# A change to a kernel

A Trainium2 kernel in raw Bass. Each change is traced through the code before it is run; then its result is given, and at the end why.

## The inputs

From the reference program:

~~~python
kernel_name = 'mk_gnn_resnorm_d4_gnn_r32_dc1c43'
~~~

The reference program's inputs, by name, type and shape:

~~~text
x: float32 [3125, 32]
src: int32 [53125]
dst: int32 [53125]
edge_attr_2: float32 [53125, 2]
L0_gnn_W_gat: float32 [32, 128]
L0_gnn_attn_l: float32 [4, 32]
L0_gnn_attn_r: float32 [4, 32]
L0_gnn_W_ih: float32 [96, 128]
L0_gnn_W_hh: float32 [96, 32]
L0_gnn_b_ih: float32 [96]
L0_gnn_b_hh: float32 [96]
L1_gnn_lambda_max: float32 [1]
L1_gnn_cheb_W: float32 [96, 32]
L1_gnn_cheb_b: float32 [32]
L1_gnn_src_W: float32 [32, 32]
L1_gnn_src_b: float32 [32]
L1_gnn_dst_W: float32 [32, 32]
L1_gnn_dst_b: float32 [32]
L1_gnn_attn: float32 [1, 32]
L2_gnn_weight: float32 [4, 4, 32, 32]
L3_gnn_beta: float32 [1]
~~~

## The kernel

This version passes the check below. Parts that the changes do not touch are left out, as marked.

~~~python
from contextlib import ExitStack
import concourse.bass as bass
from concourse import mybir
F32 = mybir.dt.float32
I32 = mybir.dt.int32
BF16 = mybir.dt.bfloat16
F16 = mybir.dt.float16
U16 = mybir.dt.uint16
ALU = mybir.AluOpType
ACT = mybir.ActivationFunctionType
X_AXIS = mybir.AxisListType.X
BIG = 1.0e30
# ... lines 13 to 16 left out
class Count:
# ... lines 18 to 21 left out
    def up(self, k=1):
        self.n += k
        return self.at()
    def at(self, ahead=0):
        if self.reg is None:
            return self.n + ahead
        return self.reg * self.per + (self.n + ahead)
# ... lines 29 to 34 left out
def gnn_kernel(nc, x, src, dst, edge_attr, W_gat, attn_l, attn_r, W_ih, W_hh, b_ih, b_hh,
# ... lines 36 to 39 left out
    P = 128
    NP = 125
    J = N // NP
    T = E // NP
    L = 25
    CH = T // L
    TURNS = (CH - 5) // 2
    HG = D + 1
# ... lines 48 to 54 left out
    YROW = CELLS * CELLS * CORNERS * D
    assert K2 * D == 512 and KU == KV == 4 and L == J and H * D == P
    assert N == NP * J and E == NP * T and T == CH * L and CH == 2 * TURNS + 5
# ... lines 58 to 67 left out
    LS = 5
    SLOTS = L // LS
    BLOCKS = J // LS
    PE_COLS = {"gat": 12, "cheb0": 14, "cheb1": 14, "gatv2": 14, "agnn": 14}
    PE_MOST = max(PE_COLS.values())
    LEAD = {name: min(PE_COLS[name], L - PE_COLS[name]) for name in ("gat", "gatv2", "agnn")}
    LOTS = 5
    PICKS = 5
    assert J == LOTS * PICKS and all(n % 2 == 0 and n <= 16 for n in PE_COLS.values())
    PAD = 4
    ROUND = float(1 << 23)
    SLOT = 16
    with ExitStack() as ctx:
        def sb(name, shape, dt=F32):
            return ctx.enter_context(nc.sbuf_tensor(name, shape, dt))
        def sem(name):
            return ctx.enter_context(nc.semaphore(name))
# ... lines 85 to 91 left out
        srcT_dram = dram("srcT_dram", (T, NP), F16)
# ... lines 93 to 160 left out
        src16 = sb("src16", [P, 2, PE_MOST * NP + PAD], F16)
# ... lines 162 to 177 left out
        ps = ctx.enter_context(nc.psum_tensor("ps", [P, 8, 512], F32))
# ... lines 179 to 186 left out
        starts32_cleared = sem("starts32_cleared")
        vec_done = sem("vec_done")
        vec_for_pe = sem("vec_for_pe")
        pe_for_vec = sem("pe_for_vec")
        group_in_psum = sem("group_in_psum")
        group_copied = sem("group_copied")
        vec_for_act = sem("vec_for_act")
        act_for_vec = sem("act_for_vec")
        vec_for_sync = sem("vec_for_sync")
        vec_for_pool = sem("vec_for_pool")
        cells_made = sem("cells_made")
        products_stored = [sem("products_stored0"), sem("products_stored1")]
        table_stored = sem("table_stored")
        dst_rows_in = [sem(f"dst_rows_in{i}") for i in range(5)]
        scattered = sem("scattered")
        first_in = sem("first_in")
        edges_in = [sem("edges_in0"), sem("edges_in1"), sem("edges_in2")]
        local_in = sem("local_in")
        agg_in = [sem(f"agg_in{m}") for m in range(J // LS)]
        block_ready = sem("block_ready")
        src_loaded = sem("src_loaded")
        rows_in = [sem("rows_in0"), sem("rows_in1")]
        srcT_made = sem("srcT_made")
        srcT_turned = sem("srcT_turned")
        srcT_ready = sem("srcT_ready")
        srcT_stored = sem("srcT_stored")
        src16_in = [sem("src16_in0"), sem("src16_in1")]
        source_hots_ready = sem("source_hots_ready")
        last_hot_ready = sem("last_hot_ready")
        last_hot_begun = sem("last_hot_begun")
        rows_gathered = sem("rows_gathered")
        half_taken = sem("half_taken")
        rows_filled = sem("rows_filled")
        nodes16_made = sem("nodes16_made")
        rows_used = sem("rows_used")
        keep_ready = sem("keep_ready")
        chunk_scanned = sem("chunk_scanned")
        rows_turned = sem("rows_turned")
        rows_flipped = sem("rows_flipped")
        scan_stored = [sem("scan_stored0"), sem("scan_stored1")]
        slot_in = [sem(f"slot_in{c}") for c in range(SLOTS)]
        slot_used = sem("slot_used")
        slot_picked = sem("slot_picked")
        slot_summed = sem("slot_summed")
        high_made = sem("high_made")
        out_stored = sem("out_stored")
        src_grid = src.rearrange("(p t) -> p t", t=T)
        dst_grid = dst.rearrange("(p t) -> p t", t=T)
        def nodes(a):
            return a.rearrange("(p j) c -> p (j c)", j=J)
        def chunks(eng, counts, step, between=None):
            before = [c.n for c, per in counts]
            step(0, 0, 0)
            step(1, 1, L)
            if between:
                between()
            counts = [(c, c.n - n if per is None else per) for (c, per), n in zip(counts, before)]
            with eng.Fori(0, TURNS) as turn:
# ... lines 245 to 250 left out
            for k in range(CH - 3, CH):
                step(k, k % 2, k * L)
        PASSES = {
            "gat": (tab0_dram, W0, scan0_dram, C0, H),
            "cheb0": (tab_cheb_dram[0], D, scanD_dram, D, 0),
            "cheb1": (tab_cheb_dram[1], D, scanD_dram, D, 0),
# ... lines 257 to 259 left out
        ORDER = list(PASSES)
# ... lines 261 to 267 left out
        def source_hots(name):
            if name == "gat":
                lots = [flat2(agg), flat2(aggn), flat2(work), flat2(work2)]
            elif name in ("cheb0", "cheb1"):
# ... lines 272 to 274 left out
            n = PE_COLS[name] * NP + PAD
# ... lines 276 to 279 left out
        def lead_columns(name, half):
            n = LEAD[name]
            cut = PE_COLS[name] // 4 * 2
            return range(cut, n) if half else range(0, cut)
        def row_gathers(name, k):
            return range(LEAD[name] if k == 0 and name in LEAD else 0, L - PE_COLS[name])
        def half_columns(name, half):
            n = PE_COLS[name]
            cut = n // 4 * 2
            return range(cut, n) if half else range(0, cut)
        def weights_ps(b, heads):
            bank, at = (6, 256 * b) if heads > 1 else (7, 425 + L * b)
            return ps[0:NP, bank, at:at + heads * L].rearrange("p (h t) -> p h t", t=L)
        att_ps = ps[0:NP, 7, 425 + 2 * L:425 + 2 * L + D]
        def scan_views(name):
            C = max(PASSES[name][4], 0) * HG or D
# ... lines 296 to 300 left out
        at = 2 * LS * YROW
        basis = edges_d[0:NP, at:at + T * CORNERS].rearrange("p (t k) -> p t k", k=CORNERS)
# ... lines 303 to 308 left out
        def lay(t, at, count):
            return [t.bitcast(BF16)[0:NP, at + i * NA:at + i * NA + N] for i in range(count)]
# ... lines 311 to 315 left out
        assert 2 * SLOTS * LS * CORNERS * D + LS * NA <= 2 * at
        with nc.Block() as block:
            @block.sync
            def _(sp):
                vec_sync, scanned = Count(), Count()
                lambda_max_row = lambda_max.partition_broadcast(NP)
                sp.dma_start(dst_i[:, :], dst_grid).then_inc(graph_loaded, SLOT)
                sp.dma_start(src_f[:, :].bitcast(I32), src_grid).then_inc(weights_loaded, SLOT)
                sp.dma_start(X[:, :, :].rearrange("p j c -> p (j c)"), nodes(x)).then_inc(x_loaded, SLOT)
                for t, a in [
                    (w_gat[:, :], W_gat),
                    (att_lr[:, 0, :], attn_l.rearrange("h f -> (h f)").partition_broadcast(D)),
                    (att_lr[:, 1, :], attn_r.rearrange("h f -> (h f)").partition_broadcast(D)),
# ... lines 329 to 338 left out
                    (att1[:, :], attn.rearrange("h f -> (h f)").partition_broadcast(NP)),
                    (scal[:, 0:1], lambda_max_row),
                    (scal[:, 1:2], beta.partition_broadcast(NP)),
                    (attr[0:NP, :, :].rearrange("p t c -> p (t c)"), edge_attr.rearrange("(p t) c -> p (t c)", t=T)),
                ]:
                    if a is lambda_max_row:
                        sp.wait_ge(tails_cleared, 1)
                        sp.dma_start(src_i[0:NP, :], src_grid).then_inc(src_loaded, SLOT)
                    sp.dma_start(t, a).then_inc(weights_loaded, SLOT)
                for u in range(KU):
                    sp.dma_start(w_spl[:, u * KV:(u + 1) * KV, :], weight[u].rearrange("v f o -> f v o"))\
                        .then_inc(weights_loaded, SLOT)
                sp.wait_ge(scan_cleared, 1)
                sp.dma_start(starts4_dram.rearrange("(p t) c -> p (t c)", t=T), scan[:, 0, 0:T * H])\
                    .then_inc(starts4_cleared, SLOT)
                def store_table(a, t):
                    sp.wait_ge(vec_for_sync, vec_sync.up())
                    sp.dma_start(nodes(a), t).then_inc(table_stored, SLOT)
                def load_edges(a, width, lots):
                    sp.wait_ge(scattered, lots * SLOT)
                    flat = a.rearrange("(p t) c -> p (t c)", t=T)
                    for i, (t0, t1) in enumerate(FILLS):
                        sp.dma_start(edges_d[:, t0 * width:t1 * width], flat[:, t0 * width:t1 * width])\
                            .then_inc(edges_in[i], SLOT)
                def clear_starts():
                    sp.wait_ge(dst_rows_in[J // LS - 1], LS * SLOT)
                    whole = scan[:, :, :].rearrange("p b c -> p (b c)")
                    flat = starts32_dram.rearrange("(p t) c -> p (t c)", t=T)
# ... lines 367 to 392 stand in the diff
                        sp.wait_ge(rows_turned, scanned.up())
# ... lines 394 to 401 stand in the diff
                           between)
                    store(1, (CH - 2) * L)
                    store(0, (CH - 1) * L)
                tabf = tab[:, :, :].rearrange("p j c -> p (j c)")
                scatf = scat[:, :, :].rearrange("p j c -> p (j c)")
                sp.wait_ge(srcT_ready, 1)
                TP = T // 5
                sp.dma_start(srcT_dram.rearrange("(i t) p -> t i p", t=TP),
                             src16[0:TP, 0, 0:5 * NP].rearrange("t (i p) -> t i p", i=5)).then_inc(srcT_stored, SLOT)
# ... lines 411 to 418 stand in the diff
                store_table(tab_fdst_dram, scatf[:, :])
                run_pass("gatv2", lambda: load_edges(starts32_dram, D, 2 * J + 3))
                tile_at, n = {}, 6 * len(GROUPS)
                for what, g in SPLINE_ORDER:
                    n += what == "transpose"
                    for j in GROUPS[g] if what == "product" else []:
                        n += 1
                        tile_at[j] = n
                for g in range(J // LS):
                    sp.wait_ge(group_copied, tile_at[(g + 1) * LS - 1])
                    sp.dma_start(tab_y_dram.rearrange("(p j r) c -> p j (r c)", j=J, r=CELLS * CELLS)
                                 [:, g * LS:(g + 1) * LS, :], staged[:, g % 2, :, :])\
                        .then_inc(products_stored[g % 2], SLOT)
                store_table(tab_x3_dram, tabf[:, 0:J * HG])
                store_table(tab_xn_dram, scatf[:, :])
                run_pass("agnn", lambda: load_edges(starts32_dram, D, 3 * J + 4))
                for j in range(0, J, LS):
                    sp.wait_ge(vec_for_sync, vec_sync.up())
                    sp.dma_start(nodes(out)[:, j * D:(j + LS) * D], X[:, j:j + LS, :].rearrange("p j c -> p (j c)"))\
                        .then_inc(out_stored, SLOT)
                sp.wait_ge(out_stored, SLOT * (J // LS))
                for b in range(2):
                    sp.wait_ge(scan_stored[b], len(ORDER) * SLOT * ((CH + 1 - b) // 2))
                sp.wait_ge(table_stored, 7 * SLOT)
                sp.wait_ge(scattered, (3 * J + len(ORDER)) * SLOT)
            @block.gpsimd
            def _(pool):
# ... lines 446 to 468 left out
                for i, (t, value) in enumerate((
                                 (w_agg[:, :], 0.0), (w_gatBD[:, :], 0.0), (w_x[:, :], 0.0),
                                 (smallT[D:D + 1, :], 1.0), (scat[:, :, :], 0.0), (mended[:, :], 0.0),
                                 (src16[:, :, :], 0.0))):
# ... lines 473 to 475 left out
                def gather(o, table, index, s):
                    pool.indirect_dma_start(o, None, table, bass.IndirectOffsetOnAxis(index, 0)).then_inc(s, SLOT)
                def scatter(table, index, rows_, last):
                    pool.indirect_dma_start(table, bass.IndirectOffsetOnAxis(index, 0), rows_, None,
# ... lines 480 to 484 left out
                def run_pass(name):
                    table, width, scan_dram, C, heads = PASSES[name]
                    n = ORDER.index(name)
                    for k in range(CH):
# ... lines 489 to 494 left out
                    for b in range(2):
                        pool.wait_ge(scan_stored[b], stored[b].up(SLOT * ((CH + 1 - b) // 2)))
# ... lines 497 to 499 left out
                    pool.wait_ge(scattered, put.at())
# ... lines 501 to 513 left out
                for name in ("cheb0", "cheb1"):
# ... lines 515 to 526 left out
                for n in range(CH * SLOTS):
                    if n >= SLOTS:
                        pool.wait_ge(slot_used, n - SLOTS + 1)
                    for t in range(LS):
                        gather(slots[:, n % SLOTS, t * CORNERS * D:(t + 1) * CORNERS * D], tab_y_dram,
                               cell_i[:, n * LS + t:n * LS + t + 1], slot_in[n % SLOTS])
                pool.wait_ge(vec_for_sync, 7)
                scatter_starts(starts32_dram, D)
                pool.wait_ge(table_stored, tables.up(2 * SLOT))
                gather(first_row[:, 0:D], tab_xn_dram, first_i[:, 0:1], first_in)
                run_pass("agnn")
            @block.tensor
            def _(pe):
                operand, group, copied = Count(), Count(), Count()
                def in_groups(product, groups=GROUPS):
                    for tiles in groups:
                        n = group.n
                        if n >= 2:
                            pe.wait_ge(group_copied, n - 1)
                        for a, j in enumerate(tiles):
                            ins = product(ps[:, n % 2, :], a, j)
                        ins.then_inc(group_in_psum, 1)
                        group.up()
                def all_copied():
                    pe.wait_ge(group_copied, group.n)
                def tile_T(t, j):
                    return t[:, j * NP:(j + 1) * NP]
                hots_n, halves = Count(), Count()
                def gather_rows(name):
                    w = GATHERED[name]
                    hots_, parts_ = source_hots(name), table_parts(name)
                    def step(k, b, t0, columns=half_columns):
                        pe.wait_ge(last_hot_ready, hots_n.up())
                        for half in range(2):
                            halves.up()
                            if halves.n > 2 or k >= 2:
                                pe.wait_ge(half_taken, halves.at(-2))
                            for i in columns(name, half):
                                for lot in range(LOTS):
                                    for part in range(3):
                                        at = lot * PICKS * w
                                        ins = pe.matmul(columns_ps[:, i, 0:PICKS * w],
                                                        hots_[b][lot][:, i * NP:i * NP + P],
                                                        parts_[:, part, at:at + PICKS * w],
                                                        start=(lot == 0 and part == 0),
                                                        stop=(lot == LOTS - 1 and part == 2))
                            ins.then_inc(rows_gathered, 1)
                    if name in LEAD:
                        step(0, 1, 0, lead_columns)
                    chunks(pe, [(hots_n, 2), (halves, 4)], step)
                def mend(name):
                    table, width, scan_dram, C, heads = PASSES[name]
                    gather_rows(name)
                    if heads == 0:
                        pe.wait_ge(rows_turned, (ORDER.index(name) + 1) * CH)
                        pe.matmul(ps[0:NP, 6, 0:C], carry_qp[:, :], scan[0:NP, 0, (L - 1) * C:L * C],
                                  start=True, stop=True).then_inc(pe_for_vec, 1)
                        return
                    pe.wait_ge(vec_for_pe, operand.up())
                    for h in range(heads):
# ... lines 587 to 595 left out
                    for h in range(heads):
                        at = (L - 1) * C + h * HG
                        ins = pe.matmul(ps[0:NP, 6, h * HG:(h + 1) * HG], crossT[:, h, :],
                                        scan[0:NP, 0, at:at + HG], start=True, stop=True)
                    ins.then_inc(pe_for_vec, 1)
                def sum_into_sources():
# ... lines 602 to 613 left out
                    with pe.Fori(0, CH - 2) as turn:
                        picked_n.enter(turn, SLOTS)
                        turn_of(False, False)
                    picked_n.leave(CH - 2)
# ... lines 618 to 660 left out
                mend("cheb0")
                mend("cheb1")
# ... lines 663 to 692 left out
            def _(act):
# ... lines 694 to 709 left out
                def last_hot(k, b, name):
                    if k >= CH:
                        return
                    hot = source_hots(name)[b][LOTS - 1]
                    act.wait_ge(source_hots_ready, dve_hots.up())
                    nc.scalar.activation(hot, src16[0:NP, b, 0:PE_COLS[name] * NP + PAD], ACT.Square,
                                         bias=last_lot_neg[:, 0:1]).then_inc(last_hot_begun, 1)
                    act.wait_ge(last_hot_begun, last_hots.up())
                    nc.scalar.activation(hot, hot, ACT.Relu, bias=1.0, scale=-1.0).then_inc(last_hot_ready, 1)
                def turn_rows(k, b, C, z):
                    act.wait_ge(chunk_scanned, scanned.up())
                    if stored[b].n or k >= 2:
                        act.wait_ge(scan_stored[b], stored[b].at())
# ... lines 723 to 726 left out
                def softmax_pass(name):
                    table, width, scan_dram, C, heads = PASSES[name]
                    z, keep, n = scan_views(name)
                    for k, b in ((0, 1), (0, 0), (1, 1)):
                        last_hot(k, b, name)
                    taken.up(2)
                    def step(k, b, t0):
                        if row_gathers(name, k):
                            act.wait_ge(rows_in[b], gathered[b].up(SLOT * len(row_gathers(name, k))))
                        act.wait_ge(half_taken, taken.up(2))
                        r = rows[0:NP, b, 0:L * width].rearrange("p (t w) -> p t w", w=width)
                        at = (heads - 1) * HG
                        nc.scalar.activation(z[b][:, at:at + D, :], r[:, :, 0:D].rearrange("p t f -> p f t"),
                                             ACT.Copy).then_inc(rows_flipped, 1)
                        act.wait_ge(vec_for_act, arg.up())
                        nc.scalar.activation(weights_ps(b, heads), rw[:, b, 1, 0:heads, :], ACT.Exp)
                        nc.scalar.activation(rw[:, b, 0, 0:heads, :], rw[:, b, 0, 0:heads, :], ACT.Exp)\
                            .then_inc(act_for_vec, 1)
                        act.wait_ge(act_for_vec, value.up())
                        nc.scalar.activation(
                            keep.rearrange("p (h g) t -> p h g t", g=HG)[:, :, :, 1:L],
                            rw[:, b, 0, 0:heads, 1:L].unsqueeze(2).broadcast_to([NP, heads, HG, L - 1]),
                            ACT.Copy).then_inc(keep_ready, 1)
                        last_hot(k + 2, b, name)
                        to, of, maxima = turn_rows(k, b, C, z[b])
                        nc.scalar.activation(maxima, mrun[:, b, 0:heads, 1:L + 1].rearrange("p h t -> p t h"),
                                             ACT.Copy)
                        nc.scalar.activation(to, of, ACT.Copy).then_inc(rows_turned, 1)
                    per = SLOT * (L - PE_COLS[name])
# ... lines 756 to 765 stand in the diff
                        taken.up(2)
                        nc.scalar.activation(z[b], rows[0:NP, b, 0:L * D].rearrange("p (t c) -> p c t", c=D),
                                             ACT.Copy).then_inc(rows_used, 1)
                        act.wait_ge(vec_for_act, arg.up())
                        nc.scalar.activation(keep[:, :, 1:L],
                                             samec[:, b, 1:L].unsqueeze(1).broadcast_to([NP, D, L - 1]),
                                             ACT.Copy).then_inc(act_for_vec, 1)
                        value.up()
                        last_hot(k + 2, b, name)
                        to, of, _ = turn_rows(k, b, D, z[b])
                        nc.scalar.activation(to, of, ACT.Copy).then_inc(rows_turned, 1)
                    chunks(act, [(arg, 2), (value, 2), (scanned, 2), (stored[0], SLOT), (stored[1], SLOT),
                                 (gathered[0], None), (gathered[1], None), (filled, 2), (taken, 4), (dve_hots, 2), (last_hots, 2)], step)
                def layer_norm():
                    apply(ACT.Sqrt, nodew[:, 7, :])
                copy_groups(lambda tiles: smallT[0:D, columns(tiles)], lambda bank, n: bank[0:D, 0:n * NP])
# ... lines 782 to 787 stand in the diff
                    copy_groups(lambda tiles: aggn[:, tiles[0]:tiles[-1] + 1, :].rearrange("p j c -> p (j c)"),
                                lambda bank, n: bank[0:NP, 0:n * P], groups=[group_])
                act.wait_ge(group_copied, group.n)
                nc.scalar.activation(aggn[:, :, 0:2 * D], aggn[:, :, 0:2 * D], ACT.Sigmoid).then_inc(act_for_vec, 1)
                value.up()
                apply(ACT.Tanh, work[:, :, :])
# ... lines 794 to 799 stand in the diff
                                groups=[group_])
                    copy_groups(lambda tiles: smallT[0:D, columns(tiles)], lambda bank, n: bank[0:D, 0:n * NP],
                                ACT.Relu, [group_])
                    copy_groups(lambda tiles: aggn[:, tiles[0]:tiles[-1] + 1, 0:2 * D],
                                lambda bank, n: bank[0:NP, 0:n * 2 * D].rearrange("p (j c) -> p j c", j=n),
                                groups=[group_])
                softmax_pass("gatv2")
                blocks_n = 0
                for what, g in SPLINE_ORDER:
                    tiles = GROUPS[g]
                    if what == "transpose":
                        while blocks_n < min(tiles[-1] // LS + 2, J // LS):
                            apply(ACT.Sqrt, nodew[:, 7, blocks_n * LS:(blocks_n + 1) * LS])
                            blocks_n += 1
                        copy_groups(lambda tiles: smallT[0:D, columns(tiles)], lambda bank, n: bank[0:D, 0:n * NP],
                                    groups=[tiles])
                        continue
                    for j in tiles:
                        lot = j // LS
                        if lot >= 2 and j % LS == 0:
                            act.wait_ge(products_stored[lot % 2], SLOT * (lot // 2))
                        made_ = ps[0:NP, group.n % 2, :].rearrange("p (u v c) -> p v u c", u=KU, v=KV)
                        to = staged[0:NP, lot % 2, j % LS, :].rearrange("p (v u a b c) -> p v u a b c", v=CELLS, u=CELLS,
                                                                   a=2, b=2)
                        act.wait_ge(group_in_psum, group.up())
                        for a in range(2):
# ... lines 826 to 836 left out
                with act.Fori(0, CH - 1) as turn:
                    slots_n.enter(turn, SLOTS)
                    high_parts()
                slots_n.leave(CH - 1)
# ... lines 841 to 847 left out
            def _(vec):
# ... lines 849 to 863 left out
                def start_hots(k, b, name):
                    making.update(lot=0 if k < CH else LOTS - 1, b=b, hots=source_hots(name)[b],
                                  n=PE_COLS[name] * NP + PAD)
                    if k < CH:
                        vec.wait_ge(src16_in[b], src16_n[b].up(SLOT))
                def more_hots(count=1):
                    for lot in range(making["lot"], min(making["lot"] + count, LOTS - 1)):
                        ins = vec.tensor_scalar(making["hots"][lot], src16[0:NP, making["b"], 0:making["n"]],
# ... lines 872 to 875 left out
                def make_picks(k, b, t0, name):
                    n = PE_COLS[name]
                    if k < CH:
                        vec.tensor_scalar(picks[:, b, :, 0:n], pick_of[:, :, bass.ds(t0 + L - n, n)], 1.0, None,
                                          ALU.mult).then_inc(vec_done, 1)
                        settle()
                def take_half(k, b, half, name, columns=half_columns, first=None, to_b=None):
                    if k >= CH:
                        return
                    width, w, n = PASSES[name][1], GATHERED[name], PE_COLS[name]
# ... lines 886 to 900 left out
                def settle():
                    more_hots()
                    vec.wait_ge(vec_done, own.up())
# ... lines 904 to 987 left out
                vec.tensor_copy(src16[0:TP, 0, 0:4 * NP], ps[0:TP, 6, 0:4 * NP])
                vec.tensor_copy(src16[0:TP, 0, 4 * NP:5 * NP], ps[0:TP, 7, 0:NP]).then_inc(srcT_ready, 1)
# ... lines 990 to 1039 left out
                def fill_edges(i, width, cs):
                    ed, (t0, t1) = edges_view(width), FILLS[i]
                    if cs[0] == 0:
                        vec.wait_ge(edges_in[i], edges_n.at())
                    for c in cs:
                        ins = vec.tensor_tensor_scan(ed[:, t0:t1, c], same_ps[:, t0:t1], ed[:, t0:t1, c],
                                                     ed[:, t0 - 1, c:c + 1] if i else 0.0, ALU.mult, ALU.add)
                    ins.then_inc(vec_done, 1)
                    settle()
                def start_fill(width, at):
                    vec.wait_ge(first_in, first_n.up(SLOT))
                    edges_n.up(SLOT)
                    vec.wait_ge(edges_in[0], edges_n.at())
                    vec.tensor_copy(edges_view(width)[:, 0, :], first_row[0:NP, at:at + width]).then_inc(vec_done, 1)
                    settle()
                    fill_edges(0, width, range(width))
                    if width == H:
                        for i in (1, 2):
                            fill_edges(i, width, range(width))
                def more_fill(k, width):
                    if width == H:
                        return
                    for i, k0, k1 in ((1, 1, 3), (2, 4, 9)):
                        if k0 <= k <= k1:
                            n = k1 - k0 + 1
                            fill_edges(i, width, range(width * (k - k0) // n, width * (k - k0 + 1) // n))
                def begin_pass(name, table_, stores):
                    w = GATHERED[name]
                    rest = bigT[0:NP, 0:J * w] if name == "gat" else scan[0:NP, 1, 0:J * w]
                    rest = rest.rearrange("p (j c) -> p j c", j=J)
                    high, mid, low = (table_parts(name)[:, i, :].rearrange("p (j c) -> p j c", j=J)
                                      for i in range(3))
                    vec.wait_ge(vec_for_sync, stores)
                    vec.tensor_copy(high, table_).then_inc(vec_done, 1)
                    settle()
                    vec.tensor_tensor(rest, table_, high, ALU.subtract).then_inc(vec_done, 1)
                    settle()
                    vec.tensor_copy(mid, rest).then_inc(vec_done, 1)
                    settle()
                    vec.tensor_tensor(rest, rest, mid, ALU.subtract).then_inc(vec_done, 1)
# ... lines 1080 to 1085 stand in the diff
                    if name in LEAD:
                        make_picks(0, 1, PE_COLS[name] - L, name)
                    else:
                        make_picks(0, 0, 0, name)
                HOT_COUNTS = [(halves, 4), (src16_n[0], SLOT), (src16_n[1], SLOT)]
                def start_scans(name):
                    z, keep, n = scan_views(name)
                    vec.memset(z[1][:, :, L - 1:L], 0.0)
                    vec.memset(keep[:, :, 0:1], 0.0)
                    vec.memset(mrun[:, 1, :, L:L + 1], -BIG).then_inc(vec_done, 1)
                    settle()
                def scan_chunk(z, keep, b):
                    width = min(z[b].shape[1], HG)
                    for c in range(0, z[b].shape[1], width):
                        flat = z[b][:, c:c + width, :].rearrange("p c t -> p (c t)")
                        ins = vec.tensor_tensor_scan(flat, keep[:, c:c + width, :].rearrange("p c t -> p (c t)"), flat,
                                                     0.0, ALU.mult, ALU.add)
                    ins.then_inc(chunk_scanned, 1)
                    scanned.up()
                def softmax_pass(name, logits, fill_width, fill_at):
                    table, width, scan_dram, C, heads = PASSES[name]
                    z, keep, n = scan_views(name)
                    start_scans(name)
                    vec.tensor_copy(same_ps, same[:, :])
                    take_half(0, 1, 0, name, lead_columns, 0, 0)
                    vec.wait_ge(rows_gathered, halves.at(1))
# ... lines 1112 to 1117 left out
                    def step(k, b, t0):
# ... lines 1119 to 1122 left out
                        vec.wait_ge(rows_gathered, halves.at(1))
                        start_hots(k + 2, b, name)
                        take_half(k, b, 1, name)
                        make_picks(k + 1, 1 - b, t0 + L, name)
                        vec.wait_ge(half_taken, halves.at())
                        vec.tensor_scalar(brk[:, :], same[:, bass.ds(t0, L)], -1.0, BIG, ALU.add, ALU.mult)
                        logits(r, t0)
# ... lines 1130 to 1155 left out
                        if scanned.n:
                            vec.wait_ge(chunk_scanned, scanned.at())
# ... lines 1158 to 1167 left out
                    for k in range(CH):
# ... lines 1169 to 1206 left out
                def block_in(m):
                    vec.wait_ge(agg_in[m], agg_n.at())
# ... lines 1209 to 1214 left out
                def sum_pass(name):
                    z, keep, n = scan_views(name)
                    start_scans(name)
                    vec.wait_ge(rows_used, used.at())
                    take_half(0, 0, 0, name)
                    def step(k, b, t0):
                        vec.tensor_scalar(samec[:, b, :], same[:, bass.ds(t0, L)], 1.0, None, ALU.mult)\
                            .then_inc(vec_for_act, 1)
                        gathered[b].up(SLOT * (L - PE_COLS[name]))
                        vec.wait_ge(rows_gathered, halves.at(1))
                        start_hots(k + 2, b, name)
                        take_half(k, b, 1, name)
                        vec.wait_ge(half_taken, halves.at())
                        vec.memset(idle[:, 15:16], 0.0).then_inc(rows_filled, 1)
                        used.up()
                        make_picks(k + 1, 1 - b, t0 + L, name)
                        more_hots(LOTS)
                        vec.wait_ge(act_for_vec, act_n.up())
                        vec.wait_ge(chunk_scanned, scanned.at())
# ... lines 1234 to 1237 left out
                        vec.wait_ge(rows_used, used.at(-1))
# ... lines 1239 to 1255 left out
                    vec.tensor_reduce(mean, x_, X_AXIS, ALU.add).then_inc(vec_done, 1)
                    settle()
                    vec.tensor_scalar(mean, mean, 1.0 / D, None, ALU.mult).then_inc(vec_done, 1)
                    settle()
                    vec.tensor_tensor(x_, x_, over(mean, D), ALU.subtract).then_inc(vec_done, 1)
                    settle()
                    vec.tensor_tensor(squares, x_, x_, ALU.mult).then_inc(vec_done, 1)
                    settle()
                    vec.tensor_reduce(rstd, squares, X_AXIS, ALU.add).then_inc(vec_done, 1)
                    settle()
                    vec.tensor_scalar(rstd, rstd, 1.0 / D, LN_EPS, ALU.mult, ALU.add).then_inc(vec_for_act, 1)
                    vec.wait_ge(act_for_vec, act_n.up())
                    vec.reciprocal(rstd, rstd).then_inc(vec_done, 1)
                    settle()
                    vec.tensor_tensor(x_, x_, over(rstd, D), ALU.mult).then_inc(ready, 1)
                    if ready is vec_done:
                        settle()
                used, kept, flipped = Count(), Count(), Count()
                tabD = tab[:, :, :].rearrange("p j c -> p (j c)")[0:NP, 0:J * D].rearrange("p (j c) -> p j c", c=D)
                tabG = tab[:, :, :].rearrange("p j c -> p (j c)")[0:NP, 0:J * HG].rearrange("p (j c) -> p j c", c=HG)
                begin_pass("gat", tab[0:NP, :, 0:D + H], 1)
                def gat_logits(r, t0):
                    ed = edges_d[0:NP, bass.ds(t0 * H, L * H)].rearrange("p (t h) -> p h t", h=H)
                    vec.tensor_tensor(logit[:, :, :], r[:, :, D:D + H].rearrange("p t h -> p h t"), ed, ALU.add)\
                        .then_inc(vec_done, 1)
                    settle()
                    vec.scalar_tensor_tensor(logit[:, :, :], logit[:, :, :], 0.2, logit[:, :, :], ALU.mult, ALU.max)\
# ... lines 1283 to 1288 stand in the diff
                    vec.tensor_tensor(aggn[:, js, :].rearrange("p j (h f) -> p j h f", h=H), num, rd, ALU.mult)\
                        .then_inc(block_ready, 1)
                vec.wait_ge(group_copied, group_n.up(3 * len(GROUPS)))
                vec.wait_ge(act_for_vec, act_n.up())
                vec.tensor_tensor(work[:, :, :], aggn[:, :, 0:D], aggn[:, :, 3 * D:4 * D], ALU.mult)\
                    .then_inc(vec_done, 1)
                settle()
                vec.tensor_tensor(work[:, :, :], work[:, :, :], aggn[:, :, 2 * D:3 * D], ALU.add)\
                    .then_inc(vec_for_act, 1)
                vec.wait_ge(act_for_vec, act_n.up())
                vec.tensor_tensor(work2[:, :, :], X[:, :, :], work[:, :, :], ALU.subtract).then_inc(vec_done, 1)
                settle()
                vec.tensor_tensor(work2[:, :, :], work2[:, :, :], aggn[:, :, D:2 * D], ALU.mult).then_inc(vec_done, 1)
                settle()
                vec.tensor_tensor(work[:, :, :], work[:, :, :], work2[:, :, :], ALU.add).then_inc(vec_done, 1)
                settle()
                vec.tensor_scalar(work2[:, :, :], work[:, :, :], 0.0, None, ALU.min).then_inc(vec_for_act, 1)
                vec.wait_ge(act_for_vec, act_n.up())
                vec.scalar_tensor_tensor(work[:, :, :], work[:, :, :], 0.0, work2[:, :, :], ALU.max, ALU.add)\
                    .then_inc(vec_done, 1)
                settle()
                vec.scalar_tensor_tensor(X[:, :, :], work[:, :, :], -1.0, X[:, :, :], ALU.add, ALU.add)\
                    .then_inc(vec_done, 1)
                settle()
                layer_norm()
                vec.tensor_tensor(tabD, X[:, :, :], over(per_node(DINV), D), ALU.mult).then_inc(vec_for_sync, 1)
# ... lines 1315 to 1320 stand in the diff
                vec.tensor_scalar(work2[:, :, :], X[:, :, :], scal[:, 4:5], None, ALU.mult).then_inc(vec_done, 1)
                settle()
                vec.scalar_tensor_tensor(aggn[:, :, D:2 * D], work[:, :, :], scal[:, 3:4], work2[:, :, :],
                                         ALU.mult, ALU.add).then_inc(vec_done, 1)
                settle()
                vec.tensor_tensor(tabD, aggn[:, :, D:2 * D], over(per_node(DINV), D), ALU.mult)\
                    .then_inc(vec_for_sync, 1)
                begin_pass("cheb1", tabD, 3)
                sum_pass("cheb1")
                vec.memset(bigT[3 * D:3 * D + 1, :], 1.0)
                vec.scalar_tensor_tensor(work2[:, :, :], aggn[:, :, D:2 * D], scal[:, 6:7], X[:, :, :],
                                         ALU.mult, ALU.subtract).then_inc(vec_done, 1)
                settle()
                for m, js in enumerate(BLOCK_OF):
                    block_in(m)
                    vec.tensor_tensor(work[:, js, :], agg[0:NP, js, 0:D], over(per_node(DSOME, js), D), ALU.mult)\
                        .then_inc(vec_done, 1)
                    settle()
                    vec.scalar_tensor_tensor(aggn[:, js, 2 * D:3 * D], work[:, js, :], scal[:, 5:6], work2[:, js, :],
                                             ALU.mult, ALU.add).then_inc(block_ready, 1)
                vec.wait_ge(group_copied, group_n.up(3 * len(GROUPS)))
                vec.tensor_copy(tabD, aggn[:, :, 0:D]).then_inc(vec_for_sync, 1)
                vec.tensor_copy(scat[0:NP, :, :], aggn[:, :, D:2 * D]).then_inc(vec_for_sync, 1)
                begin_pass("gatv2", tabD, 5)
                vec.tensor_copy(att_ps, att1[:, :]).then_inc(vec_done, 1)
                settle()
                def gatv2_logits(r, t0):
                    ed = edges_d[0:NP, bass.ds(t0 * D, L * D)].rearrange("p (t c) -> p t c", c=D)
# ... lines 1349 to 1397 left out
                for b in range(2):
                    vec.wait_ge(scan_stored[b], len(ORDER[:-1]) * SLOT * ((CH + 1 - b) // 2))
                slot_n = [Count() for c in range(SLOTS)]
                def spline_turn(t0, first):
                    if not first:
                        vec.wait_ge(slot_picked, summed.at())
                    vec.tensor_scalar(codes[:, :, :].rearrange("p s t -> p (s t)"), src_f[:, bass.ds(t0, L)], 1.0,
                                      None, ALU.mult)
                    vec.tensor_scalar(pick_bits[:, :, :, :].rearrange("p s t k -> p (s t) k"),
                                      pick_of[:, :, bass.ds(t0, L)].rearrange("p k t -> p t k"), -1.0, None,
                                      ALU.mult).then_inc(vec_done, 1)
                    settle()
                    for c in range(SLOTS):
                        slot = slots[0:NP, c, :].rearrange("p (t k f) -> p t k f", k=CORNERS, f=D)
                        msg = prod[:, c * LS:(c + 1) * LS, :]
                        high, mid, low = (parts[:, c, :, i * D:(i + 1) * D] for i in range(3))
# ... lines 1414 to 1417 left out
                        vec.tensor_tensor(slot, slot, over(basis[:, bass.ds(t0 + c * LS, LS), :], D), ALU.mult)\
                            .then_inc(vec_done, 1)
                        summed.up()
                        if not first:
                            vec.wait_ge(slot_summed, summed.at(-SLOTS))
# ... lines 1423 to 1432 left out
                        vec.wait_ge(high_made, slots_n.at())
# ... lines 1434 to 1437 left out
                        vec.tensor_tensor(low, msg, mid, ALU.subtract).then_inc(vec_done, 1)
# ... lines 1439 to 1448 left out
                with vec.Fori(0, CH - 1) as turn:
# ... lines 1450 to 1454 left out
                for c, per in per_turn:
                    c.leave(CH - 1)
                vec.wait_ge(slot_summed, CH * SLOTS)
# ... lines 1458 to 1487 left out
                def agnn_logits(r, t0):
                    ed = edges_d[0:NP, bass.ds(t0 * D, L * D)].rearrange("p (t c) -> p t c", c=D)
# ... lines 1490 to 1556 left out
~~~

## The check

Each version is built for the chip and then run in the instruction-level simulator with its race detector on. The run must end, and the outputs must be finite and agree with the reference within bounds. A version can fail by a data race, a semaphore race, a deadlock, NaN or inf, wrong values, a read of memory that it has not written, or a refusal by the build. The simulator fills memory that was never written with NaN and refuses most reads of bytes that still belong to an earlier tile. The race detector takes semaphore waits and drains, with what follows from them, as order. Queue order serves between TensorE's matmuls and transposes, except in the row-tile case below; on another engine it does not order a compute instruction's write after an earlier compute instruction's read, whatever the distance. It also counts as data races, when nothing orders them, two engines on one PSUM bank and 32-partition quadrant, reads included; two matmuls from different row tiles of one tiling mode into one bank and quadrant; and two Pool instructions in which different Q7 cores both read or both write the same 16 partitions, the cores being counted from each operand's start partition. A wait on an engine's compute instruction covers its earlier compute instructions. Most reads of SBUF or PSUM bytes last written under another tensor's name are refused, padding included.

## Change 1, to the kernel above

~~~diff
--- before.py
+++ after.py
@@ -367,26 +367,29 @@
                     for a in range(0, T * D, 2 * L * C0):
                         sp.dma_start(flat[:, a:a + 2 * L * C0], whole).then_inc(starts32_cleared, SLOT)
                 hots_n = Count()
+                def load_sources(name, k, b, t0):
+                    if k >= 2 or name in LEAD:
+                        if hots_n.n:
+                            sp.wait_ge(last_hot_ready, hots_n.at(-1))
+                    elif k == 0:
+                        sp.wait_ge(last_hot_ready, hots_n.at())
+                    hots_n.up()
+                    n = PE_COLS[name]
+                    sp.dma_start(src16[:, b, 0:n * NP], srcT_dram[bass.ds(t0 + L - n, n), :]
+                                 .rearrange("t p -> (t p)").partition_broadcast(P)).then_inc(src16_in[b], SLOT)
+                def first_sources(name):
+                    load_sources(name, 0, 0, 0)
+                    load_sources(name, 1, 1, L)
+                def load_lead(name):
+                    if hots_n.n:
+                        sp.wait_ge(last_hot_ready, hots_n.at())
+                    load_sources(name, 0, 1, PE_COLS[name] - L)
                 def run_pass(name, between=None):
                     table, width, scan_dram, C, heads = PASSES[name]
                     grid = scan_dram.rearrange("(p t) c -> p (t c)", t=T)
-                    def load_sources(k, b, t0):
-                        if k >= 2 or name in LEAD:
-                            if hots_n.n:
-                                sp.wait_ge(last_hot_ready, hots_n.at(-1))
-                        elif k == 0:
-                            sp.wait_ge(last_hot_ready, hots_n.at())
-                        hots_n.up()
-                        n = PE_COLS[name]
-                        sp.dma_start(src16[:, b, 0:n * NP], srcT_dram[bass.ds(t0 + L - n, n), :]
-                                     .rearrange("t p -> (t p)").partition_broadcast(P)).then_inc(src16_in[b], SLOT)
-                    def load_lead():
-                        if hots_n.n:
-                            sp.wait_ge(last_hot_ready, hots_n.at())
-                        load_sources(0, 1, PE_COLS[name] - L)
                     def step(k, b, t0):
-                        if k < CH - 1:
-                            load_sources(k + 1, 1 - b, t0 + L)
+                        if k < CH - 1 and (k or name in LEAD):
+                            load_sources(name, k + 1, 1 - b, t0 + L)
                         if k >= 2:
                             store(b, t0 - 2 * L)
                     def store(b, t0):
@@ -394,8 +397,8 @@
                         sp.dma_start(grid[:, bass.ds(t0 * C, L * C)], scan[:, b, 0:L * C])\
                             .then_inc(scan_stored[b], SLOT)
                     if name in LEAD:
-                        load_lead()
-                    load_sources(0, 0, 0)
+                        load_lead(name)
+                        load_sources(name, 0, 0, 0)
                     if name == "gat":
                         clear_starts()
                     chunks(sp, [(scanned, 2), (hots_n, 2)], step,
@@ -411,8 +414,10 @@
                 store_table(tab0_dram, tabf[:, :])
                 sp.wait_ge(srcT_stored, SLOT)
                 run_pass("gat", lambda: load_edges(starts4_dram, H, J))
+                first_sources("cheb0")
                 store_table(tab_cheb_dram[0], tabf[:, 0:J * D])
                 run_pass("cheb0")
+                first_sources("cheb1")
                 store_table(tab_cheb_dram[1], tabf[:, 0:J * D])
                 run_pass("cheb1")
                 store_table(tab_fsrc_dram, tabf[:, 0:J * D])
@@ -756,10 +761,11 @@
                     chunks(act, [(arg, 2), (value, 2), (scanned, 2), (stored[0], SLOT), (stored[1], SLOT),
                                  (gathered[0], per), (gathered[1], per), (taken, 4), (dve_hots, 2), (last_hots, 2)], step)
                     apply(ACT.Exp, cross[:, 0:heads * NP + heads])
+                def first_hots(name):
+                    for k in range(2):
+                        last_hot(k, k, name)
                 def sum_pass(name):
                     z, keep, n = scan_views(name)
-                    for k in range(2):
-                        last_hot(k, k, name)
                     def step(k, b, t0):
                         act.wait_ge(rows_in[b], gathered[b].up(SLOT * (L - PE_COLS[name])))
                         act.wait_ge(rows_filled, filled.up())
@@ -782,6 +788,7 @@
                 apply(ACT.Sqrt, nodew[:, 4, :])
                 act.wait_ge(starts32_cleared, SLOT * (T * D // (2 * L * C0)))
                 softmax_pass("gat")
+                first_hots("cheb0")
                 for group_ in GROUPS:
                     copy_groups(lambda tiles: bigT[:, columns(tiles)], lambda bank, n: bank[:, 0:n * NP],
                                 groups=[group_])
@@ -794,6 +801,7 @@
                 apply(ACT.Exp, work2[:, :, :])
                 layer_norm()
                 sum_pass("cheb0")
+                first_hots("cheb1")
                 sum_pass("cheb1")
                 for group_ in GROUPS:
                     copy_groups(lambda tiles: bigT[0:3 * D, columns(tiles)], lambda bank, n: bank[0:3 * D, 0:n * NP],
@@ -1080,6 +1088,9 @@
                     settle()
                     vec.tensor_copy(low, rest).then_inc(vec_done, 1)
                     settle()
+                    if name in LEAD:
+                        first_hots(name)
+                def first_hots(name):
                     for k, b in ((0, 1), (0, 0)) if name in LEAD else ((0, 0), (1, 1)):
                         start_hots(k, b, name)
                         more_hots(LOTS)
@@ -1283,6 +1294,7 @@
                         .then_inc(vec_done, 1)
                     settle()
                 softmax_pass("gat", gat_logits, H, D + H)
+                first_hots("cheb0")
                 for m, js in enumerate(BLOCK_OF):
                     block_in(m)
                     num, rd = divide(H, js)
@@ -1315,6 +1327,7 @@
                 vec.tensor_copy(aggn[:, :, 0:D], X[:, :, :])
                 begin_pass("cheb0", tabD, 2)
                 sum_pass("cheb0")
+                first_hots("cheb1")
                 for m in range(J // LS):
                     block_in(m)
                 vec.tensor_tensor(work[:, :, :], agg[0:NP, :, 0:D], over(per_node(DSOME), D), ALU.mult)
~~~

### Trace

1. The diff in order.
   - Sync, helpers: `load_sources` and `load_lead` leave `run_pass` and take a name, and `first_sources` is new. They touch `src16[:, b]`, `srcT_dram`, `src16_in[b]` and `last_hot_ready`.
   - Sync, `step`: a pass outside LEAD no longer loads at k = 0.
   - Sync, `run_pass`: loads of chunk 0 are made there only for LEAD names.
   - Sync, calls: `first_sources("cheb0")` and `first_sources("cheb1")` stand ahead of the two `store_table` calls.
   - Scalar: the two first `last_hot` calls leave `sum_pass`. `first_hots("cheb0")` follows `softmax_pass("gat")`, and `first_hots("cheb1")` follows `sum_pass("cheb0")`.
   - Vector: `begin_pass` ends with the parts, plus `first_hots` for LEAD names. The new `first_hots` holds the hot loop and the `make_picks` choice.
   - Vector, calls: `first_hots("cheb0")` follows the gat pass, and `first_hots("cheb1")` follows `sum_pass("cheb0")`. Both come before their `begin_pass`.
   - The TensorE block is not altered.

2. Source loads on Sync. Does each chunk still get one load? For cheb0, `first_sources` loads k = 0 into b = 0 and k = 1 into b = 1. Step 0 loads nothing, since `(k or name in LEAD)` is false. Step 1 loads chunk 2 into b = 0, a middle step k loads k + 1, step CH - 2 loads chunk CH - 1, and the last step loads none. That makes CH loads, as before. For gat, the lead goes into b = 1, chunk 0 into b = 0, and step 0 loads chunk 1. The counts match.

3. Overwriting `src16`. May chunk 0 of cheb0 land while gat's hots still read the buffer? `load_sources(name, 0, 0, 0)` takes the branch `elif k == 0` and waits for `last_hot_ready` at `hots_n.at()`, which covers every hot of the earlier passes. Scalar reaches that count only after its Square has read `src16`, and only after `source_hots_ready`, which follows Vector's lots. The load for k = 1 stands behind the same wait. This closes for cheb1 too, where `hots_n` has risen by CH.

4. Deadlock. Does Vector in `first_hots("cheb0")` wait for something behind itself? It needs `src16_in[0]` and `src16_in[1]`. Sync issues those after `run_pass("gat")`, whose last stores need `rows_turned`, made by Scalar in the gat pass. Scalar's own `first_hots` comes after the whole gat pass and waits for `source_hots_ready` from Vector. None of these needs the later table store. The same chain holds between cheb0 and cheb1: Sync's stores need cheb0's last `rows_turned`, Vector then makes hots, Scalar finishes them. No cycle appears in the printed lines.

5. The order of Scalar's work. `last_hot` raises `dve_hots` and `last_hots` once per call with k < CH. Two calls are moved, none is added, and both lie outside `chunks`, whose per-turn values of 2 are unchanged. The counts agree.

6. Memory under the early hots. Do cheb0's hots overlap data of the gat epilogue, such as `aggn`, `work` or `bigT`? The lots for the cheb names are in lines 272 to 274, left out, so this is not decided. The early write of `picks[:, 0]` follows the gat pass's takes, and the body of `take_half` is left out as well.

7. What `last_hot_ready` promised to TensorE. `gather_rows` reads two operands, `hots_[b][lot]` and `parts_[:, part, at:at + PICKS * w]`. The waits in its `step` are `pe.wait_ge(last_hot_ready, hots_n.up())` and `pe.wait_ge(half_taken, halves.at(-2))`. Before the change Vector wrote `high`, `mid` and `low` in `begin_pass`, settled each, and only then made the first hots. Scalar's last hot waited for those, so `last_hot_ready` carried the parts along. Is that still so? Now `first_hots("cheb1")` precedes `begin_pass("cheb1", tabD, 3)`, with `block_in`, the products on `work`, and the `tabD` write in between.

8. The TensorE stream at that point is `mend("cheb0")` directly followed by `mend("cheb1")`. The first one gathers cheb0, waits for `rows_turned` at (1 + 1)·CH = 2·CH (ORDER index 1), issues the carry matmul into bank 6 and returns. `mend("cheb1")` calls `gather_rows("cheb1")` at once. cheb1 is not in LEAD, so there is no lead step.
   - Chunk 0 needs the first cheb1 hot, which Scalar signals from its early `first_hots("cheb1")`.
   - With H halves before cheb1, half 0 raises the count to H + 1 and needs `half_taken` at H - 1. Half 1 needs H. Both are met by cheb0's own takes.
   - No wait concerns `begin_pass("cheb1")`.
   Chunk 1 needs the second early hot and `half_taken` at H + 1. That comes from Vector's `take_half(0, 0, 0, name)` in `sum_pass`, after `begin_pass`, so its reads are ordered. The two halves of chunk 0 are not.

9. Does another path supply the missing order? The wait `rows_turned` at 2·CH concerns cheb0's scans only. `pe_for_vec` runs from TensorE to Vector; even if Vector waits for the carry matmul before `begin_pass`, that matmul stands ahead of the gather and does not cover it. Sync's `store_table` touches no semaphore that the gather waits for. `chunks` calls `step(0, 0, 0)` straight away. The body of `step` is printed in full from its first wait to its matmuls. The Trainium skill's architecture page says that engines run in parallel and synchronise only through semaphores, so program placement on Vector gives TensorE no order.

10. Consequence. Vector's `tensor_copy(high, table_)`, `tensor_copy(mid, rest)` and `tensor_copy(low, rest)` for cheb1 write the memory that the first gather matmuls read, with nothing to order the two. TensorE is likely ahead, because Vector still has the Chebyshev arithmetic and the table store to wait for. It would then gather cheb0's rows or half-written parts, giving wrong numbers as well.

11. The same loss for cheb0. Its parts come after `layer_norm()` while its hots come before the gate arithmetic. TensorE's lines 618 to 660 ahead of `mend("cheb0")` are left out, so an earlier wait there is unknown. The group matmuls with their `group_copied` waits precede the layer norm in dataflow, and nothing printed covers the parts. The verdict does not need this case.

12. Forecast. Load counts, buffer reuse of `src16` and the absence of a cycle all close. The fault met first is the unordered read of the table parts by TensorE against Vector's writes in `begin_pass`, certain for cheb1 on every schedule. Wrong values would follow from the same hole, but the race detector should name it first. An overlap of the early hots with live data remains possible and would most likely show as a race too.

Verdict before the run: it fails with a data race (chance of passing: 4 in 100).

### Result

The version failed with a data race.

~~~text
PsumBankConflict: PSUM bank conflict (core 0): Activation READ(ps) and the earlier PE WRITE(ps) both use PSUM bank 0, partitions 0-31, and nothing orders them: the earlier instruction is PE instruction #3390 and engine Activation is only synchronized with PE instructions through #3389.
Prior Instruction I-7186 :  PE Matmult wait:S[half_taken]>=35 out=[dt.float32@ps_set:[[4096, 128], [1, 160]]] in=[dt.bfloat16@nodes16_set:[[3125, 125], [1, 160]], dt.bfloat16@edges_d_set:[[27200, 125], [1, 128]]] start_tensor_calc=True stop_tensor_calc=False tile_size=(128, 128) tile_position=(0, 0) 
Current Instruction I-14420 : ACT Activation wait:S[group_in_psum]>=21 out=[dt.float32@aggn_set+3072:[[3200, 125], [1, 128]]] in=[dt.float32@ps_set:[[4096, 125], [1, 128]], 0, 1, 0] func=ActivationFunctionType.Copy  update:S[group_copied]++1
~~~

## Trying a fix

Scalar's copy of tile 24 into `aggn`, waiting `group_in_psum` >= 21, reads PSUM bank 0 while a TensorE gather matmul writes it. With CH = 17, gat takes 2 + 34 = 36 halves, so `half_taken` >= 35 marks cheb0's first half, 37 - 2. Formerly `last_hot_ready` came after `begin_pass("cheb0")`, itself behind Vector's wait for `group_copied`, 3 * 7 = 21. The moved `first_hots("cheb0")` cut that chain. The same slip frees both cheb gathers from the writes of `high`, `mid` and `low`, as steps 7 to 11 feared. TensorE needs a signal made after the last part. Put in `begin_pass` and waited for in `gather_rows`, it restores both orders for every pass; waiting only for `group_copied` would leave the parts unordered.

~~~diff
--- before.py
+++ after.py
@@ -217,4 +217,5 @@
         rows_gathered = sem("rows_gathered")
         half_taken = sem("half_taken")
+        parts_ready = sem("parts_ready")
         rows_filled = sem("rows_filled")
         nodes16_made = sem("nodes16_made")
@@ -577,4 +578,5 @@
                                                         stop=(lot == LOTS - 1 and part == 2))
                             ins.then_inc(rows_gathered, 1)
+                    pe.wait_ge(parts_ready, ORDER.index(name) + 1)
                     if name in LEAD:
                         step(0, 1, 0, lead_columns)
@@ -1087,6 +1089,6 @@
                     vec.tensor_tensor(rest, rest, mid, ALU.subtract).then_inc(vec_done, 1)
                     settle()
-                    vec.tensor_copy(low, rest).then_inc(vec_done, 1)
-                    settle()
+                    vec.tensor_copy(low, rest).then_inc(parts_ready, 1)
+                    vec.wait_ge(parts_ready, ORDER.index(name) + 1)
                     if name in LEAD:
                         first_hots(name)
~~~

The `parts_ready` wait puts both cheb gathers behind their parts and, through Vector's `group_copied` wait, behind the copy of tile 24. Vector waits on each increment before the next pass, so the counts stay ordered, and dropping one `vec_done` increment with its `settle` keeps `own` level. The early hots stay. The remaining risks are a left-out `begin_pass` call for agnn, likely present, and early hots in `edges_d` meeting live data in left-out lines. Chance of passing: 84 in 100.

The patched version passed the check.

The run confirms the order on bank 0 and, since it ended, the left-out agnn `begin_pass` that the forecast guessed at. It also settles the other stated risk: the early hots meet no live data unordered in the left-out lines. The patched version was not run on a chip. The patch cures the fault. "Restores both orders for every pass" overstates: in LEAD passes `first_hots` still follows the parts, so the wait adds none there. The early loads and hots stay; only the gather's early start goes.

## Why change 1 failed

The deciding rule is the message's own: two engines on one PSUM bank and quadrant must be ordered. The Trainium skill's PSUM page backs it. Before the change, Scalar also made cheb0's first hots in `sum_pass`, after its own gate copies, so `last_hot_ready` implied them. A chip can be harmed: where the two accesses overlap, the page gives a hardware error and wrong reads, and a gather that runs first overwrites the product before the copy.

The trace in hindsight. The trace chose the wrong pair: it blamed Vector's parts writes in cheb1, while the message names a PSUM bank in cheb0. The underlying loss, an early `last_hot_ready`, was found in step 7. Step 12 is false in "The fault met first is the unordered read of the table parts". Step 11 had cheb0 in hand but left it on left-out TensorE lines; it did not ask which bank the gather takes. Step 10 is false where it has Vector wait for the table store: `vec.wait_ge(vec_for_sync, stores)` waits for Vector's own write of `tabD`, and Sync's store raises `table_stored` instead. The race it argues for does not need that wait. The result settles that no left-out wait orders the two, and that one lot of cheb0's hots, whose place step 6 left open, lies in `edges_d`. The cheb1 parts race follows from the printed waits but no run reported it; the patched version closes it through `parts_ready`.

To carry over. When a producer's signal is moved earlier, list everything its old position implied to each waiter, here finished PSUM copies as well as written table parts, and make sure that another wait covers each one that is still needed.
